# A change to a kernel

A Trainium2 kernel in raw Bass. Each change is traced through the code before it is run; then its result is given, and at the end why.

## The inputs

From the reference program:

~~~python
kernel_name = 'mk_prb_d2_jaxref_r8_6e8930'
~~~

The reference program's inputs, by name, type and shape:

~~~text
L0_attn_x: float32 [4, 512, 128]
L0_attn_wq: float32 [128, 128]
L0_attn_wk: float32 [128, 128]
L0_attn_wv: float32 [128, 128]
L0_attn_wa: float32 [128, 256]
L0_attn_wg: float32 [128, 128]
L0_attn_wo: float32 [128, 128]
L0_attn_rms_scale: float32 [128]
L0_ffn_wqkv: float32 [24, 128]
L0_ffn_w1: float32 [8, 704, 128]
L0_ffn_w2: float32 [8, 128, 352]
L1_attn_A_log: float32 [128, 16]
L1_attn_B_mat: float32 [128, 16]
L1_attn_C_mat: float32 [128, 16]
L1_attn_D_vec: float32 [128]
L1_attn_W_dt: float32 [128, 128]
L1_attn_b_dt: float32 [128]
L1_ffn_router_w: float32 [128, 64]
L1_ffn_router_b: float32 [64]
L1_ffn_w1: float32 [64, 128, 32]
L1_ffn_b1: float32 [64, 32]
L1_ffn_w2: float32 [64, 32, 128]
L1_ffn_b2: float32 [64, 128]
L1_ffn_sw1: float32 [2, 128, 256]
L1_ffn_sb1: float32 [2, 256]
L1_ffn_sw2: float32 [2, 256, 128]
L1_ffn_sb2: float32 [2, 128]
~~~

## The kernel

This version passes the check below. Parts that the changes do not touch are left out, as marked.

~~~python
import math
from contextlib import ExitStack
import concourse.bass as bass
from concourse import mybir
ALU = mybir.AluOpType
ACT = mybir.ActivationFunctionType
AX = mybir.AxisListType.X
F32 = mybir.dt.float32
F32R = mybir.dt.float32r
BF16 = mybir.dt.bfloat16
P = 128
TB = 512
ROUND_TURN = 1.5 * 2.0 ** 10
ROUND_INT = 1.5 * 2.0 ** 23
V_RMS, V_D, V_BDT, V_SB2, V_SB1, V_B1 = 0, 1, 2, 3, 5, 9
N_VEC = 25
class Chain:
    def __init__(self, eng, sem, at=0):
        self.eng, self.sem, self.base, self.n = eng, sem, at, 0
    def __call__(self, ins):
        ins.then_inc(self.sem, 1)
        self.n += 1
        self.wait()
    def wait(self):
        self.eng.wait_ge(self.sem, self.base + self.n)
def program(nc, x, wq, wk, wv, wa, wg, wo, rms_scale, wqkv, w1, w2, A_log, B_mat, C_mat, D_vec, W_dt, b_dt,
            router_w, router_b, rw1, rb1, rw2, rb2, sw1, sb1, sw2, sb2, out):
    NB, T, D = x.shape
    NTOK = NB * T
    NT = NTOK // P
    TPB = TB // P
    E0, F2, _ = w1.shape
    F = F2 // 2
    FT = [(s, min(P, F - s)) for s in range(0, F, P)]
    NF = len(FT)
    E1, _, H1 = rw1.shape
    GE = P // H1
    NG = E1 // GE
    NS = A_log.shape[1]
    ES, _, HS = sw1.shape
    NSH = ES * HS // P
    LN_EPS, RMS_EPS = 1e-5, 1e-6
    TOPK = 2
    ROW = D + 2
    NTILE = NTOK * TOPK // P + E0 - 1
    XRING, ORING, TRING = 14, 4, 3
    H0_BANKS, X_BANK, H_BANK, O_BANK, ATT_BANK = ((0, 1), (2, 3)), 4, 5, 6, 7
# ... lines 48 to 52 left out
    slots = nc.dram_tensor("slots", (NTILE * P, ROW), F32).ap()
    parts = nc.dram_tensor("parts", (NTOK * TOPK + NTILE * P, D), F32).ap()
    with ExitStack() as ctx:
        def sb(name, shape, dt=F32):
            return ctx.enter_context(nc.sbuf_tensor(name, shape, dt))
# ... lines 58 to 64 stand in the diff
        turn_raw = sb("turn_raw", [P, 2, P])
        turn_hi = sb("turn_hi", [P, 2, P], F32R)
        turn_lo = sb("turn_lo", [P, 2, P], F32R)
        rout_raw = sb("rout_raw", [P, E1])
# ... lines 69 to 78 stand in the diff
        sb2_sum = sb("sb2_sum", [P, 1])
        ssm_raw = sb("ssm_raw", [P, 3, NS])
        ssm_a = sb("ssm_a", [P, NS])
        ssm_cb = sb("ssm_cb", [P, NS])
        def here():
            return (nc.sbuf_base + 31) // 32 * 32
        def over(base, limit):
            offset = base
            def place(name, shape, dt=F32):
                nonlocal offset
                t = nc.alloc_sbuf_tensor_at(name, shape, dt, offset=offset)
                offset += (math.prod(shape[1:]) * 4 + 31) // 32 * 32
                assert offset <= limit, (name, offset, limit)
# ... lines 92 to 98 stand in the diff
        loaded = over(base, nc.sbuf_base)
        x_tile = [loaded(f"x_tile_{r}", [P, ROW]) for r in range(XRING)]
        base = here()
# ... lines 102 to 109 left out
        t_out = [in_tiles(f"t_out_{r}", [P, P]) for r in range(ORING)]
        base = here()
# ... lines 112 to 124 stand in the diff
        score0 = sb("score0", [P, NT, E0])
        fill = sb("fill", [P, ROW])
        numbers = sb("numbers", [P, NTILE], mybir.dt.int32)
        spare = sb("spare", [P, NTILE])
        part = sb("part", [P, NTILE], mybir.dt.uint32)
        per_e = sb("per_e", [P, 5, E0])
        per_t = sb("per_t", [P, 4, NT])
        to_slot = [sb(f"to_slot_{k}", [P, NT], mybir.dt.uint32) for k in range(TOPK)]
        counts = sb("counts", [1, 2, NTILE])
# ... lines 134 to 146 stand in the diff
        w_out = sb("w_out", [P, E0, NF, P])
        later = over(base, nc.sbuf_base)
# ... lines 149 to 153 left out
        base = here()
# ... lines 155 to 158 left out
        first = over(base, nc.sbuf_base)
        rows = [first(f"rows_{k}", [P, NT, ROW]) for k in range(TOPK)]
        proj_hi = first("proj_hi", [P, 6, P], F32R)
        proj_lo = first("proj_lo", [P, 6, P], F32R)
        wo_sb = first("wo_sb", [P, P])
# ... lines 164 to 174 left out
        ps = [psum[:, n, :] for n in range(8)]
        x_in = [sem(f"x_in{b}") for b in range(NB)]
        turn_in, proj_in, late_in = sem("turn_in"), sem("proj_in"), sem("late_in")
# ... lines 178 to 192 left out
        fill_ready, slots_filled, pads_ready = sem("fill_ready"), sem("slots_filled"), sem("pads_ready")
        chosen_ready, ranked, slots_ready = sem("chosen_ready"), sem("ranked"), sem("slots_ready")
        tile_e_ready, rows_doubled, scattered = sem("tile_e_ready"), sem("rows_doubled"), sem("scattered")
        x_tile_in = [sem(f"x_tile_in{r}") for r in range(XRING)]
        x_turned, x_hi_ready, x_lo_ready = sem("x_turned"), sem("x_hi_ready"), sem("x_lo_ready")
        h0_made, sil_ready, gated, h_turned = sem("h0_made"), sem("sil_ready"), sem("gated"), sem("h_turned")
        part_ready = sem("part_ready")
# ... lines 200 to 206 stand in the diff
        logits_made, r1_arg, r1_exp = sem("logits_made"), sem("r1_arg"), sem("r1_exp")
# ... lines 208 to 214 left out
        def product(pe, acc, w_hi, w_lo, m_hi, m_lo):
            pe.matmul(acc, w_hi, m_hi, start=True, stop=False)
            pe.matmul(acc, w_lo, m_hi, start=False, stop=False)
            return pe.matmul(acc, w_hi, m_lo, start=False, stop=True)
        def blk(buf, b):
            return buf[:, b * TB:(b + 1) * TB]
# ... lines 221 to 233 stand in the diff
        GSTEPS = GPI * NBLK
# ... lines 235 to 240 left out
        A = {n: a[:, :] for n, a in at.items()}
        block = ctx.enter_context(nc.Block())
        @block.sync
        def _(sp):
# ... lines 245 to 264 left out
            sp.dma_start(turn_raw[0:3 * E0, 0, :], wqkv).then_inc(turn_in, 16)
            sp.dma_start(turn_raw[:, 1, :], W_dt).then_inc(turn_in, 16)
            sp.dma_start(vec_raw[V_RMS:V_RMS + 1, :], row(rms_scale)).then_inc(turn_in, 16)
            sp.dma_start(vec_raw[V_D:V_D + 1, :], row(D_vec)).then_inc(turn_in, 16)
            sp.dma_start(vec_raw[V_BDT:V_BDT + 1, :], row(b_dt)).then_inc(turn_in, 16)
            sp.dma_start(vec_raw[V_SB2:V_SB2 + ES, :], sb2).then_inc(turn_in, 16)
# ... lines 271 to 275 left out
            for n, w in enumerate((wk, wv, None, None, wg, wq)):
                if w is not None:
                    sp.dma_start(proj_raw[:, n, :], w).then_inc(proj_in, 16)
# ... lines 279 to 294 stand in the diff
            load_group(0, 0)
# ... lines 296 to 305 stand in the diff
            for b in range(NB):
                sp.dma_start(both[:, b * TPB:(b + 1) * TPB, :, :].rearrange("p c k d -> p c (k d)"),
                             parts_v[:, b * TPB:(b + 1) * TPB, :]).then_inc(both_in[b], 16)
            with sp.Fori(0, NG // GPI - 1) as i:
                for j in range(GPI):
                    sp.wait_ge(g_split, i * GPI + j + 1)
                    load_group_w1(i * GPI + GPI + j, j)
                for j in range(GPI):
                    sp.wait_ge(g_out, i * GSTEPS + (j + 1) * NBLK)
                    load_group_w2(i * GPI + GPI + j, j)
            for b in range(NB):
                sp.wait_ge(x2_ready, b + 1)
# ... lines 318 to 321 left out
        def _(pool):
            own = Chain(pool, pool_own)
            own(pool.memset(ident[:, :], 0.0))
            own(pool.affine_select(out=ident[:, :], in_=ident[:, :], compare_op=ALU.not_equal, fill=1.0,
                                   base=0, pattern=[[-1, P]], channel_multiplier=1))
# ... lines 327 to 334 left out
            own(pool.affine_select(out=lower[:, :], in_=lower[:, :], compare_op=ALU.is_gt, fill=0.0,
                                   base=0, pattern=[[1, P]], channel_multiplier=-1))
# ... lines 337 to 348 left out
            for e in range(E0):
                pool.wait_ge(e_copied, 2 * e + 1)
                split(e_t[e % 2][:, :], w_hi[:, e, :], w_lo[:, e, :])
                pool.nop().then_inc(e_split, 1)
# ... lines 353 to 355 left out
                if e == 3:
# ... lines 357 to 359 left out
                    pool.nop().then_inc(pads_ready, 1)
            pool.wait_ge(slots_ready, 1)
            pool.wait_ge(slots_filled, 16)
            for t in range(NT):
                for k in range(TOPK):
# ... lines 365 to 370 stand in the diff
                own(pool.affine_select(out=sel_v, in_=sel_v, compare_op=ALU.not_equal, fill=1.0,
                                       base=-first, pattern=[[-1, E1], [0, H1]], channel_multiplier=1))
            pool.wait_ge(late_in, 16 * 8)
            split(rout_raw[:, :], rout_hi[:, :], rout_lo[:, :])
            split(sw1_raw[:, :, :], sw1_hi[:, :, :], sw1_lo[:, :, :])
            own(pool.tensor_tensor(ssm_cb[:, :], ssm_raw[:, 1, :], ssm_raw[:, 2, :], ALU.mult))
            pool.nop().then_inc(weights_split, 1)
            def split_group(j):
                split(g_raw1[j][:, :, :].rearrange("p e h -> p (e h)"), g_hi[j][:, :], g_lo[j][:, :])
                own(pool.tensor_copy(sel_now[j][:, :], sel[:, j * P:(j + 1) * P]))
                pool.nop().then_inc(g_split, 1)
# ... lines 382 to 395 stand in the diff
            for b in range(POOL_LOGS):
                pool.wait_ge(sp_exp, b + 1)
                e, _, p = softplus_bufs[b]
# ... lines 399 to 404 left out
                pool.nop().then_inc(sp_poly, 1)
# ... lines 406 to 429 left out
        def _(act):
# ... lines 431 to 440 left out
            for b in range(NBLK):
                act.wait_ge(turned, b + 1)
                act.activation(blk(xn_hi, b), ps[b][:, :], ACT.Copy).then_inc(hi_ready, 1)
            def copy_expert(e):
# ... lines 445 to 448 left out
                act.nop().then_inc(e_copied, 1)
                act.wait_ge(e_turned, 2 * e + 2)
                own(act.activation(w_out[:, e, 0:2, :], ps[5][:, 0:2 * P].rearrange("p (c d) -> p c d", d=P),
                                   ACT.Copy))
                own(act.activation(w_out[0:FT[2][1], e, 2, :], ps[5][0:FT[2][1], 2 * P:3 * P], ACT.Copy))
                act.nop().then_inc(e_copied, 1)
            act.wait_ge(consts_ready, 2)
            copy_expert(0)
# ... lines 457 to 463 stand in the diff
            act.activation(pair[:, :, :], pair[:, :, :], ACT.Exp).then_inc(r0_exp, 1)
# ... lines 465 to 473 left out
            for b in range(NBLK):
                act.wait_ge(turned, NBLK + b + 1)
                act.activation(blk(xr_hi, b), ps[1 + b][:, :], ACT.Identity,
                               scale=vec_t[:, V_RMS:V_RMS + 1]).then_inc(hi_ready, 1)
# ... lines 478 to 523 stand in the diff
                    act.wait_ge(h0_made, n - TRING + 1)
                act.activation(xt_hi[n % TRING][:, :], ps[X_BANK][:, 0:P], ACT.Copy).then_inc(x_hi_ready, 1)
            def tile_silu(n):
# ... lines 527 to 529 left out
                act.activation(t_sil[n % 2][:, :], ps[H0_BANKS[n % 2][0]][:, 0:F], ACT.Silu).then_inc(sil_ready, 1)
            def copy_hidden(n):
# ... lines 532 to 534 left out
                act.activation(t_hid_t[n % 2][:, :], ps[H_BANK][:, 0:NF * P], ACT.Copy).then_inc(h_copied, 1)
            def weigh_out(n):
                act.wait_ge(o_made, n + 1)
                if n >= ORING:
# ... lines 539 to 546 stand in the diff
                if n + 2 < NTILE:
                    copy_x(n + 2)
                if 0 <= n - 2 < NTILE:
# ... lines 550 to 558 stand in the diff
            act.activation(warm[:, 0:1], half_pi[:, :], ACT.Sqrt)
            act.wait_ge(var_ready, 3)
            act.activation(nrm[:, 1, :], nrm[:, 0, :], ACT.Sqrt).then_inc(root_ready, 1)
            act.activation(warm[:, 1:2], half_pi[:, :], ACT.Exp)
            for b in range(NBLK):
                act.wait_ge(turned, 2 * NBLK + b + 1)
                own(act.activation(blk(u_t, b), ps[b][:, :], ACT.Copy))
                act.activation(blk(xn_hi, b), blk(u_t, b), ACT.Copy).then_inc(hi_ready, 1)
            for b in range(NBLK):
                act.wait_ge(dt_made, b + 1)
                own(act.activation(blk(dt_t, b), ps[4 + b][:, :], ACT.Identity, bias=vec_t[:, V_BDT:V_BDT + 1]))
                act.nop().then_inc(dt_left, 1)
# ... lines 571 to 575 left out
            for c in range(NSH * NBLK):
                k, tb = divmod(c, NBLK)
                if c == NBLK:
# ... lines 579 to 585 left out
                    for b in range(NBLK):
                        e, l, _ = softplus_bufs[b]
# ... lines 588 to 618 left out
        def _(dve):
# ... lines 620 to 640 left out
            for t in range(NT):
                dve.tensor_scalar(rows[0][:, t, 0:D], res[:, t, :], mv[:, t, 0:1], nrm[:, 2, t:t + 1],
                                  ALU.subtract, ALU.mult).then_inc(tok_ready, 1)
# ... lines 644 to 650 left out
            dve.nop().then_inc(small_copied, 1)
            for b in range(NBLK):
                dve.wait_ge(hi_ready, b + 1)
                dve.tensor_tensor(blk(xn_lo, b), ps[b][:, :], blk(xn_hi, b).bitcast(F32), ALU.subtract
                                  ).then_inc(lo_ready, 1)
# ... lines 656 to 662 stand in the diff
                return a[:, :, None, :].to_broadcast([P, NT, E0, E0])
# ... lines 664 to 666 left out
            lg, ex, den, chosen = (rsm[:, n, :, :] for n in range(4))
# ... lines 668 to 670 left out
            dve.nop().then_inc(r0_arg, 1)
            dve.wait_ge(root_ready, 2)
            own(dve.reciprocal(nrm[:, 5, :], nrm[:, 4, :]))
            dve.nop().then_inc(rms_ready, 1)
# ... lines 675 to 680 left out
            best, rest = den, chosen
# ... lines 682 to 732 left out
            dve.nop().then_inc(slots_ready, 1)
# ... lines 734 to 738 left out
            dve.nop().then_inc(tile_e_ready, 1)
            for b in range(NBLK):
# ... lines 741 to 808 stand in the diff
                                  ALU.subtract).then_inc(x_lo_ready, 1)
                dve.tensor_tensor(part[:, n:n + 1], x_tile[n % XRING][:, D + 1:D + 2], spare[:, n:n + 1], ALU.max
                                  ).then_inc(part_ready, 1)
            def gate(n):
                dve.wait_ge(sil_ready, n + 1)
                if n >= TRING:
                    dve.wait_ge(h_turned, n - TRING + 1)
# ... lines 816 to 832 stand in the diff
                for k in range(TOPK):
                    own(dve.tensor_tensor(r, r, both[:, b * TPB:(b + 1) * TPB, k, :], ALU.add))
                for t in range(b * TPB, (b + 1) * TPB):
                    dve.bn_stats(stats[:, t, :], res[:, t, :]).then_inc(dve_own, 1)
# ... lines 837 to 881 left out
            dve.nop().then_inc(cw_ready, 1)
            def split_cw(b):
                dve.wait_ge(cw_turned, b + 1)
                own(dve.tensor_copy(blk(cw_hl, b), ps[b % 2][:, :]))
                low = cw_hl[E1:P, b * TB:(b + 1) * TB]
                own(dve.tensor_tensor(low, ps[b % 2][E1:P, :], low.bitcast(F32), ALU.subtract))
# ... lines 888 to 894 stand in the diff
                own(dve.tensor_scalar(mask[:, :], e[:, :], 2.0 ** -6, None, ALU.is_lt))
                own(dve.copy_predicated(l[:, :], mask[:, :].bitcast(mybir.dt.uint32), p[:, :]))
                own(dve.scalar_tensor_tensor(blk(dt_t, b), blk(dt_t, b), 0.0, l[:, :], ALU.max, ALU.add))
                own(dve.tensor_tensor(blk(win_t, b), blk(dt_t, b), blk(u_t, b), ALU.mult))
                dve.nop().then_inc(win_ready, 1)
            for b in range(NBLK):
                split_cw(b)
            for b in range(POOL_LOGS, NBLK):
                e, _, p = softplus_bufs[b]
# ... lines 904 to 942 left out
        def _(pe):
# ... lines 944 to 955 left out
            def turn_expert(e):
# ... lines 957 to 960 left out
                for half in range(2):
                    for n, (f0, m) in enumerate(FT):
                        ins = pe.transpose(ps[6 + half][:, f0:f0 + m], e_raw1[j][0:m, half * NF + n, :],
                                           ident[0:m, 0:m])
                ins.then_inc(e_turned, 1)
                for n, (f0, m) in enumerate(FT):
                    ins = pe.transpose(ps[5][0:m, n * P:(n + 1) * P], e_raw2[j][:, f0:f0 + m], ident[:, :])
# ... lines 968 to 975 left out
            for t in range(NT):
                pe.wait_ge(qkv_t_copied, t // TPB + 1)
                ins = pe.transpose(ps[0][:, t * 3 * E0:(t + 1) * 3 * E0], qkv_t[:, t * P:(t + 1) * P],
                                   ident[0:3 * E0, 0:3 * E0])
            ins.then_inc(qkv_made, 1)
# ... lines 981 to 987 left out
            pe.matmul(ps[0][:, 0:P], lower[:, :], chosen, start=True, stop=True)
# ... lines 989 to 1029 stand in the diff
                pe.wait_ge(x_tile_in[n % XRING], 16 * (n // XRING + 1))
                if n >= 1:
                    pe.wait_ge(x_lo_ready, n)
                pe.transpose(ps[X_BANK][:, 0:P], x_tile[n % XRING][:, 0:D], ident[:, :]).then_inc(x_turned, 1)
            def hidden(n):
# ... lines 1035 to 1038 left out
                half = [slice(0, F), slice(F, F2)]
# ... lines 1040 to 1046 left out
                for c in range(2):
                    ins = pe.matmul(acc[c], xt_lo[n % TRING][:, :], w_hi[:, e, half[c]].rearrange("p a f -> p (a f)"),
                                    start=False, stop=True)
                ins.then_inc(h0_made, 1)
            def turn_hidden(n):
# ... lines 1052 to 1054 left out
                for c in range(NF):
                    ins = pe.transpose(ps[H_BANK][:, c * P:(c + 1) * P], t_hid[n % TRING][:, c * P:(c + 1) * P],
                                       ident[:, :])
                ins.then_inc(h_turned, 1)
            def output(n):
                e = expert_of(n)
                pe.wait_ge(h_copied, n + 1)
                if n >= 1:
                    pe.wait_ge(o_out, n)
                for c in range(NF):
                    ins = pe.matmul(ps[O_BANK][:, 0:P], t_hid_t[n % 2][:, c * P:(c + 1) * P],
                                    w_out[:, e, c, :].rearrange("p a d -> p (a d)"),
                                    start=(c == 0), stop=(c == NF - 1))
                ins.then_inc(o_made, 1)
            pe.wait_ge(e_copied, 2 * E0)
# ... lines 1070 to 1079 stand in the diff
                    hidden(n)
                if n + 2 < NTILE:
                    turn_x(n + 2)
                if 0 <= n - 2 < NTILE:
# ... lines 1084 to 1092 stand in the diff
            for b in range(NBLK):
                pe.wait_ge(hi_ready, 2 * NBLK + b + 1)
                pe.wait_ge(lo_ready, 2 * NBLK + b + 1)
                product(pe, ps[b][0:E1, :], rout_hi[:, :], rout_lo[:, :], blk(xn_hi, b), blk(xn_lo, b)
# ... lines 1097 to 1099 left out
            for b in range(NBLK):
                pe.wait_ge(lg_biased, b + 1)
                for n in range(TPB):
                    t = b * TPB + n
                    ins = pe.transpose(ps[t // 8][:, (t % 8) * E1:(t % 8 + 1) * E1],
# ... lines 1105 to 1209 left out
~~~

## The check

Each version is built for the chip and then run in the instruction-level simulator with its race detector on. The run must end, and the outputs must be finite and agree with the reference within bounds. A version can fail by a data race, a semaphore race, a deadlock, NaN or inf, wrong values, a read of memory that it has not written, or a refusal by the build. The simulator fills memory that was never written with NaN and refuses most reads of bytes that still belong to an earlier tile. The race detector takes semaphore waits and drains, with what follows from them, as order. Queue order serves between TensorE's matmuls and transposes, except in the row-tile case below; on another engine it does not order a compute instruction's write after an earlier compute instruction's read, whatever the distance. It also counts as data races, when nothing orders them, two engines on one PSUM bank and 32-partition quadrant, reads included; two matmuls from different row tiles of one tiling mode into one bank and quadrant; and two Pool instructions in which different Q7 cores both read or both write the same 16 partitions, the cores being counted from each operand's start partition. A wait on an engine's compute instruction covers its earlier compute instructions. Most reads of SBUF or PSUM bytes last written under another tensor's name are refused, padding included.

## Change 1, to the kernel above

~~~diff
--- before.py
+++ after.py
@@ -58,7 +58,6 @@
         def sem(name):
             return ctx.enter_context(nc.semaphore(name))
         ident = sb("ident", [P, P])
-        sel = sb("sel", [P, NG * P], BF16)
         ones = sb("ones", [P, TB])
         half_pi = sb("half_pi", [P, 1])
         warm = sb("warm", [P, 3])
@@ -69,10 +68,6 @@
         rout_hi = sb("rout_hi", [P, E1], F32R)
         rout_lo = sb("rout_lo", [P, E1], F32R)
         rbias = sb("rbias", [E1, 1])
-        sw1_raw = sb("sw1_raw", [P, ES, HS])
-        sw1_hi = sb("sw1_hi", [P, ES, HS], F32R)
-        sw1_lo = sb("sw1_lo", [P, ES, HS], F32R)
-        sw2_sb = sb("sw2_sb", [P, NSH, P])
         b2_sb = sb("b2_sb", [E1, P])
         vec_raw = sb("vec_raw", [N_VEC, P])
         vec_t = sb("vec_t", [P, N_VEC])
@@ -92,7 +87,10 @@
                 return t
             return place
         res = sb("res", [P, NT, P])
+        base = here()
         xn_tok = sb("xn_tok", [P, NT, P])
+        held = over(base, nc.sbuf_base)
+        kept = [held(f"kept_{n}", [P, TB]) for n in range(4)]
         base = here()
         xr_tok = sb("xr_tok", [P, NT, P])
         qkv_t = over(base, nc.sbuf_base)("qkv_t", [3 * E0, NTOK])
@@ -112,13 +110,23 @@
         xr_hi = sb("xr_hi", [P, NTOK], F32R)
         xr_lo = sb("xr_lo", [P, NTOK], F32R)
         both = over(base, nc.sbuf_base)("both", [P, NT, TOPK, P])
+        turning = over(base, nc.sbuf_base)
+        turn_k = [turning(f"turn_k_{r}", [P, TB]) for r in range(2)]
+        turn_th = [turning(f"turn_th_{r}", [P, TB]) for r in range(2)]
+        turn_sin, turn_cos, turn_two = (turning(f"turn_{n}", [P, TB]) for n in ("sin", "cos", "two"))
+        theta_mask = turning("theta_mask", [P, TB])
         stats = sb("stats", [P, NT, 6])
         mv = sb("mv", [P, NT, 2])
         nrm = sb("nrm", [P, 6, NT])
         qkv = sb("qkv", [P, NT, 3 * E0])
+        base = here()
         pair = sb("pair", [P, NT, E0 * E0])
+        held = over(base, nc.sbuf_base)
+        kept += [held(f"kept_{n}", [P, TB]) for n in range(4, 6)]
         base = here()
         pair2 = sb("pair2", [P, NT, E0 * E0])
+        held = over(base, nc.sbuf_base)
+        kept += [held(f"kept_{n}", [P, TB]) for n in range(6, 8)]
         proj_raw = over(base, nc.sbuf_base)("proj_raw", [P, 6, P])
         rsm = sb("rsm", [P, 4, NT, E0])
         rrow = sb("rrow", [P, 3, NT])
@@ -134,13 +142,24 @@
         above = sb("above", [1, NTILE, E0])
         tile_e = sb("tile_e", [1, NTILE], mybir.dt.int32)
         base = here()
-        at_all = sb("at_all", [P, 13, TB])
+        at_all = sb("at_all", [P, 12, TB])
         at = {n: at_all[:, i, :] for i, n in enumerate((
-            "k", "kv", "ar", "ai", "sq", "m2", "mag", "decay", "theta", "neg", "q", "s0", "s1"))}
+            "k", "kv", "ar", "ai", "sq", "m2", "mag", "decay", "neg", "q", "s0", "s1"))}
+        kept = [a[:, :] for a in kept] + list(at.values())
+        held = {n: kept[i * NB:(i + 1) * NB] for i, n in enumerate(("kv", "q", "ar", "ai", "decay"))}
         staged = over(base, nc.sbuf_base)
         e_raw1 = [staged(f"e_raw1_{j}", [P, 2 * NF, P]) for j in range(2)]
         e_raw2 = [staged(f"e_raw2_{j}", [P, F]) for j in range(2)]
         e_t = [staged(f"e_t_{j}", [P, F2]) for j in range(2)]
+        base = here()
+        for_front = sb("for_front", [P, 6, TB])
+        front = [[for_front[:, 3 * r + n, :] for n in range(3)] for r in range(2)]
+        shared = over(base, nc.sbuf_base)
+        sw1_raw = shared("sw1_raw", [P, ES, HS])
+        sw1_hi = shared("sw1_hi", [P, ES, HS], F32R)
+        sw1_lo = shared("sw1_lo", [P, ES, HS], F32R)
+        sw2_sb = shared("sw2_sb", [P, NSH, P])
+        sel = nc.alloc_sbuf_tensor_at("sel", [P, NG * P], BF16, offset=base + 4 * TB * 4)
         base = here()
         w_hi = sb("w_hi", [P, E0, F2], F32R)
         w_lo = sb("w_lo", [P, E0, F2], F32R)
@@ -200,7 +219,8 @@
         h_copied, o_made, o_out = sem("h_copied"), sem("o_made"), sem("o_out")
         o_sent = [sem(f"o_sent{r}") for r in range(ORING)]
         both_in = [sem(f"both_in{b}") for b in range(NB)]
-        att_pe, att_act, att_dve = sem("att_pe"), sem("att_act"), sem("att_dve")
+        fr_pe, fr_act, fr_dve = sem("fr_pe"), sem("fr_act"), sem("fr_dve")
+        back_pe, back_act, back_dve = sem("back_pe"), sem("back_act"), sem("back_dve")
         dt_made, dt_left, sp_exp, sp_log = sem("dt_made"), sem("dt_left"), sem("sp_exp"), sem("sp_log")
         sp_poly, win_ready = sem("sp_poly"), sem("win_ready")
         lg_made, lg_biased = sem("lg_made"), sem("lg_biased")
@@ -221,13 +241,19 @@
         act_passed, pool_passed = sem("act_passed"), sem("pool_passed")
         NBLK = NB
         STEPS = 24
-        N_ATT_PE, N_ATT_ACT, N_ATT_DVE = 7, 16, 29
-        AHEAD_STEPS = 34
-        att_steps = [(i, s) for i in range(NB) for s in range(STEPS)]
+        PAIRS = [(b, b + 1) for b in range(0, NB, 2)]
+        def numbered(stages):
+            order = [(name, b) for pair_ in PAIRS for stage in stages for b in pair_ for name in stage]
+            return {what: n + 1 for n, what in enumerate(order)}
+        FR_PE = numbered((("k", "v", "ar", "ai", "g", "q"),))
+        FR_ACT = numbered((("k", "ar", "ar2", "ai", "ai2", "abs"), ("silu",), ("sqrt",), ("sigmoid", "arctan")))
+        FR_DVE = numbered((("kv",), ("m2", "clamp"), ("den", "inv0", "inv1", "tan"), ("q",), ("neg", "sign"),
+                           ("th0", "th1", "whole", "rest")))
+        FR_BANK = {n: 2 + i for i, n in enumerate(("k", "v", "ar", "ai", "g", "q"))}
+        BACK_ACT, BACK_DVE = 5, 15
+        BACK_AT = (-2, 8, 18, 28)
         def beside(n):
-            left = len(att_steps) - AHEAD_STEPS
-            done = [AHEAD_STEPS + left * m // NTILE for m in (n, n + 1)]
-            return att_steps[done[0]:done[1]]
+            return [(b, n - first) for b, first in enumerate(BACK_AT) if 0 <= n - first <= 10]
         CW_STEPS = (4, 4, 5, 5)
         POOL_LOGS = 2
         GPI = 2
@@ -279,16 +305,15 @@
             sp.dma_start(proj_raw[:, 2:4, :], wa.rearrange("d (c h) -> d c h", h=P)).then_inc(proj_in, 16)
             sp.dma_start(wo_sb[:, :], wo).then_inc(proj_in, 16)
             load_expert(1, 1)
-            sp.wait_ge(fill_ready, 1)
-            sp.dma_start(slots.rearrange("(n p) r -> p n r", p=P),
-                         fill[:, None, :].to_broadcast([P, NTILE, ROW])).then_inc(slots_filled, 16)
             for e in range(2, E0):
                 sp.wait_ge(e_turned, 2 * (e - 2) + 2)
                 load_expert(e, e % 2)
+                if e == 5:
+                    sp.wait_ge(fill_ready, 1)
+                    sp.dma_start(slots.rearrange("(n p) r -> p n r", p=P),
+                                 fill[:, None, :].to_broadcast([P, NTILE, ROW])).then_inc(slots_filled, 16)
             sp.dma_start(rout_raw[:, :], router_w).then_inc(late_in, 16)
             sp.dma_start(rbias[:, :], router_b.rearrange("(e a) -> e a", a=1)).then_inc(late_in, 16)
-            sp.dma_start(sw1_raw[:, :, :], sw1.rearrange("e d h -> d e h")).then_inc(late_in, 16)
-            sp.dma_start(sw2_sb[:, :, :], sw2.rearrange("e (c h) d -> h (e c) d", h=P)).then_inc(late_in, 16)
             sp.dma_start(b2_sb[:, :], rb2).then_inc(late_in, 16)
             for n, w in enumerate((A_log, B_mat, C_mat)):
                 sp.dma_start(ssm_raw[:, n, :], w).then_inc(late_in, 16)
@@ -296,10 +321,14 @@
             load_group(1, 1)
             sp.wait_ge(scattered, 16 * NT * TOPK)
             for n in range(NTILE):
+                if n == XRING:
+                    sp.wait_ge(fr_dve, len(FR_DVE))
+                    sp.dma_start(sw1_raw[:, :, :], sw1.rearrange("e d h -> d e h")).then_inc(late_in, 16)
+                    sp.dma_start(sw2_sb[:, :, :], sw2.rearrange("e (c h) d -> h (e c) d", h=P)).then_inc(late_in, 16)
                 if n >= XRING:
                     sp.wait_ge(o_sent[(n - XRING) % ORING], 16 * ((n - XRING) // ORING + 1))
                 sp.dma_start(x_tile[n % XRING][:, :], slots[n * P:(n + 1) * P, :]).then_inc(x_tile_in[n % XRING], 16)
-            sp.wait_ge(att_pe, NB * N_ATT_PE)
+            sp.wait_ge(back_dve, NB * BACK_DVE)
             for r in range(ORING):
                 sp.wait_ge(o_sent[r], 16 * ((NTILE - 1 - r) // ORING + 1))
             parts_v = parts[NTILE * P:NTILE * P + NTOK * TOPK, :].rearrange("(c p k) d -> p c (k d)", p=P, k=TOPK)
@@ -365,6 +394,14 @@
                     pool.indirect_dma_start(
                         out=slots, out_offset=bass.IndirectOffsetOnAxis(ap=to_slot[k][:, t:t + 1], axis=0),
                         in_=rows[k][:, t, :], in_offset=None).then_inc(scattered, 16)
+            def send(n):
+                pool.wait_ge(o_out, n + 1)
+                pool.wait_ge(part_ready, n + 1)
+                pool.indirect_dma_start(
+                    out=parts, out_offset=bass.IndirectOffsetOnAxis(ap=part[:, n:n + 1], axis=0),
+                    in_=t_out[n % ORING][:, :], in_offset=None).then_inc(o_sent[n % ORING], 16)
+            for n in range(NTILE):
+                send(n)
             own(pool.memset(sel[:, :], 0.0))
             sel_v = sel[:, :].rearrange("p (c h) -> p c h", h=H1)
             for first in (0, E1):
@@ -382,14 +419,6 @@
             for j in range(GPI):
                 pool.wait_ge(g_in[j], 16)
                 split_group(j)
-            def send(n):
-                pool.wait_ge(o_out, n + 1)
-                pool.wait_ge(part_ready, n + 1)
-                pool.indirect_dma_start(
-                    out=parts, out_offset=bass.IndirectOffsetOnAxis(ap=part[:, n:n + 1], axis=0),
-                    in_=t_out[n % ORING][:, :], in_offset=None).then_inc(o_sent[n % ORING], 16)
-            for n in range(NTILE):
-                send(n)
             pool.wait_ge(sp_exp, 1)
             for j in range(DECS):
                 own(pool.memset(dec[j][:, :].rearrange("p (b t) -> p b t", t=TB)[:, :, 0:1], 0.0))
@@ -457,7 +486,6 @@
             for b in range(NBLK):
                 act.wait_ge(qkv_t_made, b + 1)
                 act.activation(blk(qkv_t, b), ps[b][0:3 * E0, :], ACT.Copy).then_inc(qkv_t_copied, 1)
-            act.nop().then_inc(att_act, 1)
             copy_expert(1)
             copy_expert(2)
             act.wait_ge(r0_arg, 1)
@@ -478,46 +506,42 @@
             for e in range(5, E0):
                 copy_expert(e)
             act.wait_ge(e_split, E0)
-            def attention(i, s):
-                att = Chain(act, att_act, i * N_ATT_ACT + 1 + att_done(s))
-                bank = ps[ATT_BANK][:, :]
-                def pe_step(n):
-                    act.wait_ge(att_pe, i * N_ATT_PE + n)
-                def dve_step(n):
-                    act.wait_ge(att_dve, i * N_ATT_DVE + 1 + n)
-                if s == 1:
-                    pe_step(1)
-                    att(act.activation(A["k"], bank, ACT.Copy))
-                if s == 5:
-                    pe_step(3)
-                    att(act.activation(A["ar"], bank, ACT.Copy))
-                    att(act.activation(A["sq"], A["ar"], ACT.Square))
-                if s == 7:
-                    pe_step(4)
-                    att(act.activation(A["ai"], bank, ACT.Copy))
-                    att(act.activation(A["m2"], A["ai"], ACT.Square))
-                    att(act.activation(A["neg"], A["ar"], ACT.Abs))
-                if s == 9:
-                    pe_step(5)
-                    dve_step(3)
-                    att(act.activation(A["sq"], bank, ACT.Silu))
-                    att(act.activation(A["mag"], A["m2"], ACT.Sqrt))
-                if s == 11:
-                    pe_step(6)
-                    att(act.activation(A["q"], bank, ACT.Copy))
-                if s == 13:
-                    att(act.activation(A["decay"], A["mag"], ACT.Sigmoid))
-                    dve_step(7)
-                    att(act.activation(A["theta"], A["k"], ACT.Arctan))
-                if s == 17:
-                    dve_step(18)
-                    att(act.activation(A["m2"], A["theta"], ACT.Abs))
-                    att(act.activation(A["mag"], A["theta"], ACT.Sin, scale=math.pi))
-                    att(act.activation(A["k"], A["m2"], ACT.Sin, scale=-math.pi, bias=half_pi[:, 0:1]))
-                    att(act.activation(A["theta"], A["mag"], ACT.Square))
-                    att(act.activation(A["m2"], A["theta"], ACT.Copy, scale=-2.0, bias=1.0))
-            def att_done(s):
-                return sum(n for at_step, n in ((1, 1), (5, 2), (7, 3), (9, 2), (11, 1), (13, 2), (17, 5)) if at_step < s)
+            step = Chain(act, fr_act)
+            for pair_ in PAIRS:
+                for r, b in enumerate(pair_):
+                    t1 = front[r][0]
+                    for name, to in (("k", t1), ("ar", held["ar"][b])):
+                        act.wait_ge(fr_pe, FR_PE[name, b])
+                        if name == "k" and b >= 2:
+                            act.wait_ge(fr_dve, FR_DVE["rest", b - 2])
+                        step(act.activation(to, ps[FR_BANK[name]][:, :], ACT.Copy))
+                    step(act.activation(held["decay"][b], held["ar"][b], ACT.Square))
+                    act.wait_ge(fr_pe, FR_PE["ai", b])
+                    step(act.activation(held["ai"][b], ps[FR_BANK["ai"]][:, :], ACT.Copy))
+                    act.wait_ge(fr_dve, FR_DVE["kv", b])
+                    step(act.activation(t1, held["ai"][b], ACT.Square))
+                    step(act.activation(held["q"][b], held["ar"][b], ACT.Abs))
+                for r, b in enumerate(pair_):
+                    act.wait_ge(fr_pe, FR_PE["g", b])
+                    step(act.activation(front[r][1], ps[FR_BANK["g"]][:, :], ACT.Silu))
+                for r, b in enumerate(pair_):
+                    act.wait_ge(fr_dve, FR_DVE["clamp", b])
+                    step(act.activation(held["decay"][b], front[r][0], ACT.Sqrt))
+                for r, b in enumerate(pair_):
+                    act.wait_ge(fr_dve, FR_DVE["tan", b])
+                    step(act.activation(held["decay"][b], held["decay"][b], ACT.Sigmoid))
+                    step(act.activation(front[r][0], front[r][0], ACT.Arctan))
+            def attention(b, at_step):
+                step = Chain(act, back_act, b * BACK_ACT + 3 * (at_step > 3))
+                th, k = turn_th[b % 2][:, :], turn_k[b % 2][:, :]
+                if at_step == 3:
+                    act.wait_ge(back_dve, b * BACK_DVE + 5)
+                    step(act.activation(turn_cos[:, :], th, ACT.Abs))
+                    step(act.activation(turn_sin[:, :], th, ACT.Sin, scale=math.pi))
+                    step(act.activation(k, turn_cos[:, :], ACT.Sin, scale=-math.pi, bias=half_pi[:, 0:1]))
+                if at_step == 4:
+                    step(act.activation(th, turn_sin[:, :], ACT.Square))
+                    step(act.activation(turn_cos[:, :], th, ACT.Copy, scale=-2.0, bias=1.0))
             def copy_x(n):
                 act.wait_ge(x_turned, n + 1)
                 if n >= TRING:
@@ -539,8 +563,6 @@
                     act.wait_ge(o_sent[n % ORING], 16 * (n // ORING))
                 act.activation(t_out[n % ORING][:, :], ps[O_BANK][:, 0:P], ACT.Copy,
                                scale=x_tile[n % XRING][:, D:D + 1]).then_inc(o_out, 1)
-            for i, s in att_steps[:AHEAD_STEPS]:
-                attention(i, s)
             for n in range(-2, NTILE + 3):
                 if 0 <= n - 1 < NTILE:
                     tile_silu(n - 1)
@@ -550,9 +572,8 @@
                     copy_hidden(n - 2)
                 if n >= 3:
                     weigh_out(n - 3)
-                if 0 <= n < NTILE:
-                    for i, s in beside(n):
-                        attention(i, s)
+                for b, at_step in beside(n):
+                    attention(b, at_step)
             act.wait_ge(late_in, 16 * 8)
             own(act.activation(ssm_a[:, :], ssm_raw[:, 0, :], ACT.Exp))
             own(act.activation(ssm_a[:, :], ssm_a[:, :], ACT.Copy, scale=-1.0))
@@ -656,7 +677,6 @@
             dve.wait_ge(qkv_made, 1)
             own(dve.tensor_copy(qkv[:, :, :].rearrange("p t c -> p (t c)"), ps[0][:, 0:NT * 3 * E0]))
             dve.nop().then_inc(qkv_copied, 1)
-            dve.nop().then_inc(att_dve, 1)
             def over_e(a):
                 return a[:, :, :, None].to_broadcast([P, NT, E0, E0])
             def over_j(a):
@@ -741,68 +761,71 @@
                 dve.wait_ge(hi_ready, NBLK + b + 1)
                 dve.scalar_tensor_tensor(blk(xr_lo, b), ps[1 + b][:, :], vec_t[:, V_RMS:V_RMS + 1],
                                          blk(xr_hi, b).bitcast(F32), ALU.mult, ALU.subtract).then_inc(lo_ready, 1)
-            def attention(i, s):
-                att = Chain(dve, att_dve, i * N_ATT_DVE + 1 + att_done(s))
-                bank = ps[ATT_BANK][:, :]
-                def pe_step(n):
-                    dve.wait_ge(att_pe, i * N_ATT_PE + n)
-                def act_step(n):
-                    dve.wait_ge(att_act, i * N_ATT_ACT + 1 + n)
-                if s == 3:
-                    pe_step(2)
-                    act_step(1)
-                    att(dve.tensor_tensor(A["kv"], bank, A["k"], ALU.mult))
-                if s == 8:
-                    act_step(5)
-                    att(dve.tensor_tensor(A["m2"], A["m2"], A["sq"], ALU.add))
-                    att(dve.tensor_scalar(A["m2"], A["m2"], 2.0 ** -110, 2.0 ** 117, ALU.max, ALU.min))
-                if s == 11:
-                    act_step(8)
-                    att(dve.tensor_tensor(A["k"], A["neg"], A["mag"], ALU.add))
-                    att(dve.reciprocal(A["m2"][:, 0:TB // 2], A["k"][:, 0:TB // 2]))
-                if s == 12:
-                    att(dve.reciprocal(A["m2"][:, TB // 2:TB], A["k"][:, TB // 2:TB]))
-                    att(dve.tensor_tensor(A["k"], A["ai"], A["m2"], ALU.mult))
-                if s == 13:
-                    att(dve.tensor_scalar(A["neg"], A["ar"], 0.0, -2.0, ALU.is_lt, ALU.mult))
-                    att(dve.tensor_scalar(A["m2"], A["neg"], 1.0, 1.0 / math.pi, ALU.add, ALU.mult))
-                if s == 14:
-                    act_step(11)
-                    att(dve.tensor_tensor(A["theta"], A["theta"], A["m2"], ALU.mult))
-                    att(dve.scalar_tensor_tensor(A["theta"], A["neg"], -0.25, A["theta"], ALU.mult, ALU.add))
-                    att(dve.tensor_scalar(A["ar"], A["theta"], ROUND_TURN, ROUND_TURN, ALU.add, ALU.subtract))
-                    att(dve.tensor_tensor(A["ai"], A["theta"], A["ar"], ALU.subtract))
-                if s == 15:
-                    att(dve.tensor_tensor_scan(A["k"], ones[:, :], A["ar"], 0.0, ALU.mult, ALU.add))
-                    att(dve.tensor_tensor_scan(A["theta"], ones[:, :], A["ai"], 0.0, ALU.mult, ALU.add))
-                if s == 16:
-                    att(dve.tensor_scalar(A["ar"], A["k"], ROUND_INT, ROUND_INT, ALU.add, ALU.subtract))
-                    att(dve.tensor_tensor(A["k"], A["k"], A["ar"], ALU.subtract))
-                    att(dve.tensor_tensor(A["theta"], A["k"], A["theta"], ALU.add))
-                if s == 17:
-                    act_step(9)
-                    att(dve.tensor_tensor(A["q"], A["q"], A["sq"], ALU.mult))
-                if s == 18:
-                    act_step(16)
-                    att(dve.scalar_tensor_tensor(A["neg"], A["mag"], 2.0, A["k"], ALU.mult, ALU.mult))
-                    att(dve.tensor_tensor(A["k"], A["kv"], A["m2"], ALU.mult))
-                if s == 19:
-                    att(dve.tensor_tensor(A["mag"], A["kv"], A["neg"], ALU.mult))
-                    att(dve.tensor_tensor_scan(A["ai"], A["decay"], A["mag"], 0.0, ALU.mult, ALU.add))
-                if s == 20:
-                    att(dve.tensor_tensor_scan(A["ar"], A["decay"], A["k"], 0.0, ALU.mult, ALU.add))
-                    att(dve.tensor_tensor(A["ar"], A["ar"], A["m2"], ALU.mult))
-                if s == 21:
-                    att(dve.tensor_tensor(A["ai"], A["ai"], A["neg"], ALU.mult))
-                    att(dve.tensor_tensor(A["ar"], A["ar"], A["ai"], ALU.add))
-                    att(dve.tensor_tensor(A["kv"], A["ar"], A["q"], ALU.mult))
-                if s == 23:
-                    pe_step(7)
-                    r = res[:, i * TPB:(i + 1) * TPB, :].rearrange("p t d -> p (t d)")
-                    att(dve.tensor_tensor(r, r, bank, ALU.add))
-            def att_done(s):
-                return sum(n for at_step, n in ((3, 1), (8, 2), (11, 2), (12, 2), (13, 2), (14, 4), (15, 2), (16, 3),
-                                                (17, 1), (18, 2), (19, 2), (20, 2), (21, 3), (23, 1)) if at_step < s)
+            step = Chain(dve, fr_dve)
+            half = [slice(0, TB // 2), slice(TB // 2, TB)]
+            for pair_ in PAIRS:
+                for r, b in enumerate(pair_):
+                    dve.wait_ge(fr_pe, FR_PE["v", b])
+                    dve.wait_ge(fr_act, FR_ACT["k", b])
+                    step(dve.tensor_tensor(held["kv"][b], ps[FR_BANK["v"]][:, :], front[r][0], ALU.mult))
+                for r, b in enumerate(pair_):
+                    t1 = front[r][0]
+                    dve.wait_ge(fr_act, FR_ACT["ai2", b])
+                    step(dve.tensor_tensor(t1, t1, held["decay"][b], ALU.add))
+                    step(dve.tensor_scalar(t1, t1, 2.0 ** -110, 2.0 ** 117, ALU.max, ALU.min))
+                for r, b in enumerate(pair_):
+                    t1, _, t3 = front[r]
+                    dve.wait_ge(fr_act, FR_ACT["sqrt", b])
+                    step(dve.tensor_tensor(t3, held["q"][b], held["decay"][b], ALU.add))
+                    for h in half:
+                        step(dve.reciprocal(t1[:, h], t3[:, h]))
+                    step(dve.tensor_tensor(t1, held["ai"][b], t1, ALU.mult))
+                for r, b in enumerate(pair_):
+                    dve.wait_ge(fr_pe, FR_PE["q", b])
+                    step(dve.tensor_tensor(held["q"][b], ps[FR_BANK["q"]][:, :], front[r][1], ALU.mult))
+                for r, b in enumerate(pair_):
+                    _, t2, t3 = front[r]
+                    step(dve.tensor_scalar(t2, held["ar"][b], 0.0, -2.0, ALU.is_lt, ALU.mult))
+                    step(dve.tensor_scalar(t3, t2, 1.0, 1.0 / math.pi, ALU.add, ALU.mult))
+                for r, b in enumerate(pair_):
+                    t1, t2, t3 = front[r]
+                    dve.wait_ge(fr_act, FR_ACT["arctan", b])
+                    step(dve.tensor_tensor(t1, t1, t3, ALU.mult))
+                    step(dve.scalar_tensor_tensor(t1, t2, -0.25, t1, ALU.mult, ALU.add))
+                    step(dve.tensor_scalar(held["ar"][b], t1, ROUND_TURN, ROUND_TURN, ALU.add, ALU.subtract))
+                    step(dve.tensor_tensor(held["ai"][b], t1, held["ar"][b], ALU.subtract))
+            def attention(b, at_step):
+                done = (0, 1, 2, 5, 5, 5, 7, 9, 11, 14, 14)
+                step = Chain(dve, back_dve, b * BACK_DVE + done[at_step])
+                th, k = turn_th[b % 2][:, :], turn_k[b % 2][:, :]
+                kv, q, ar, ai, decay = (held[n][b] for n in ("kv", "q", "ar", "ai", "decay"))
+                sin, cos, two = turn_sin[:, :], turn_cos[:, :], turn_two[:, :]
+                if at_step == 0:
+                    step(dve.tensor_tensor_scan(k, ones[:, :], ar, 0.0, ALU.mult, ALU.add))
+                if at_step == 1:
+                    step(dve.tensor_tensor_scan(th, ones[:, :], ai, 0.0, ALU.mult, ALU.add))
+                if at_step == 2:
+                    step(dve.tensor_scalar(ar, k, ROUND_INT, ROUND_INT, ALU.add, ALU.subtract))
+                    step(dve.tensor_tensor(k, k, ar, ALU.subtract))
+                    step(dve.tensor_tensor(th, k, th, ALU.add))
+                if at_step == 5:
+                    dve.wait_ge(back_act, b * BACK_ACT + 5)
+                    step(dve.scalar_tensor_tensor(two, sin, 2.0, k, ALU.mult, ALU.mult))
+                    step(dve.tensor_tensor(k, kv, cos, ALU.mult))
+                if at_step == 6:
+                    step(dve.tensor_tensor(sin, kv, two, ALU.mult))
+                    step(dve.tensor_tensor_scan(ai, decay, sin, 0.0, ALU.mult, ALU.add))
+                if at_step == 7:
+                    step(dve.tensor_tensor_scan(ar, decay, k, 0.0, ALU.mult, ALU.add))
+                    step(dve.tensor_tensor(ar, ar, cos, ALU.mult))
+                if at_step == 8:
+                    step(dve.tensor_tensor(ai, ai, two, ALU.mult))
+                    step(dve.tensor_tensor(ar, ar, ai, ALU.add))
+                    step(dve.tensor_tensor(kv, ar, q, ALU.mult))
+                if at_step == 10:
+                    dve.wait_ge(back_pe, b + 1)
+                    r = res[:, b * TPB:(b + 1) * TPB, :].rearrange("p t d -> p (t d)")
+                    step(dve.tensor_tensor(r, r, ps[ATT_BANK][:, :], ALU.add))
             def split_x(n):
                 dve.wait_ge(x_hi_ready, n + 1)
                 dve.tensor_tensor(xt_lo[n % TRING][:, :], ps[X_BANK][:, 0:P], xt_hi[n % TRING][:, :].bitcast(F32),
@@ -816,17 +839,14 @@
                 dve.tensor_tensor(t_hid[n % TRING][:, 0:F], t_sil[n % 2][:, :], ps[H0_BANKS[n % 2][1]][:, 0:F],
                                   ALU.mult
                                   ).then_inc(gated, 1)
-            for i, s in att_steps[:AHEAD_STEPS]:
-                attention(i, s)
             for n in range(-2, NTILE + 1):
                 if n + 2 < NTILE:
                     split_x(n + 2)
                 if 0 <= n - 1 < NTILE:
                     gate(n - 1)
-                if 0 <= n < NTILE:
-                    for i, s in beside(n):
-                        attention(i, s)
-            dve.wait_ge(att_dve, NB * N_ATT_DVE + 1)
+                for b, at_step in beside(n):
+                    attention(b, at_step)
+            dve.wait_ge(back_dve, NB * BACK_DVE)
             for b in range(NBLK):
                 dve.wait_ge(both_in[b], 16)
                 r = res[:, b * TPB:(b + 1) * TPB, :]
@@ -888,7 +908,7 @@
                 dve.nop().then_inc(cw_split, 1)
             def softplus(b):
                 e, l, p = softplus_bufs[b]
-                mask = at["theta"]
+                mask = theta_mask
                 dve.wait_ge(sp_log, b + 1)
                 if b < POOL_LOGS:
                     dve.wait_ge(sp_poly, b + 1)
@@ -989,41 +1009,18 @@
             pe.matmul(ps[0][:, P:2 * P], ones[:, 0:P], chosen, start=True, stop=True).then_inc(ranked, 1)
             turn_expert(6)
             turn_expert(7)
-            def attention(i, s):
-                bank = ps[ATT_BANK]
-                def project(n):
-                    product(pe, bank[:, :], proj_hi[:, n, :], proj_lo[:, n, :],
-                            xr_hi[:, i * TB:(i + 1) * TB], xr_lo[:, i * TB:(i + 1) * TB]).then_inc(att_pe, 1)
-                def act_step(n):
-                    pe.wait_ge(att_act, i * N_ATT_ACT + 1 + n)
-                def dve_step(n):
-                    pe.wait_ge(att_dve, i * N_ATT_DVE + 1 + n)
-                if s == 0:
-                    act_step(0)
-                    dve_step(0)
-                    project(0)
-                if s == 2:
-                    act_step(1)
-                    project(1)
-                if s == 4:
-                    dve_step(1)
-                    project(2)
-                if s == 6:
-                    act_step(2)
-                    project(3)
-                if s == 8:
-                    act_step(4)
-                    project(4)
-                if s == 10:
-                    act_step(7)
-                    project(5)
-                if s == 22:
-                    act_step(9)
-                    dve_step(28)
+            def project(b, n, name, left_by, left):
+                if b > 0:
+                    pe.wait_ge(left_by, left[b - 1])
+                product(pe, ps[FR_BANK[name]][:, :], proj_hi[:, n, :], proj_lo[:, n, :], blk(xr_hi, b), blk(xr_lo, b)
+                        ).then_inc(fr_pe, 1)
+            def attention(b, at_step):
+                if at_step == 9:
+                    pe.wait_ge(back_dve, b * BACK_DVE + 14)
                     for n in range(TPB):
-                        ins = pe.matmul(bank[:, n * P:(n + 1) * P], at["kv"][:, n * P:(n + 1) * P], wo_sb[:, :],
-                                        start=True, stop=True)
-                    ins.then_inc(att_pe, 1)
+                        ins = pe.matmul(ps[ATT_BANK][:, n * P:(n + 1) * P], held["kv"][b][:, n * P:(n + 1) * P],
+                                        wo_sb[:, :], start=True, stop=True)
+                    ins.then_inc(back_pe, 1)
             def expert_of(n):
                 return bass.ds(pe.value_load(tile_e[0:1, n:n + 1], min_val=0, max_val=E0 - 1), 1)
             def turn_x(n):
@@ -1070,10 +1067,17 @@
             pe.wait_ge(weights_split, 1)
             pe.wait_ge(hi_ready, 2 * NBLK)
             pe.wait_ge(lo_ready, 2 * NBLK)
-            for i, s in att_steps[:AHEAD_STEPS]:
-                attention(i, s)
+            for pair_ in PAIRS:
+                for b in pair_:
+                    project(b, 0, "k", fr_act, [FR_ACT["k", c] for c in range(NB)])
+                    project(b, 1, "v", fr_dve, [FR_DVE["kv", c] for c in range(NB)])
+                    project(b, 2, "ar", fr_act, [FR_ACT["ar", c] for c in range(NB)])
+                    project(b, 3, "ai", fr_act, [FR_ACT["ai", c] for c in range(NB)])
+                    project(b, 4, "g", fr_act, [FR_ACT["silu", c] for c in range(NB)])
+                    project(b, 5, "q", fr_dve, [FR_DVE["q", c] for c in range(NB)])
             pe.wait_ge(e_split, E0)
             pe.wait_ge(tile_e_ready, 1)
+            pe.wait_ge(fr_dve, len(FR_DVE))
             pe.wait_ge(pads_ready, 1)
             for n in range(-2, NTILE + 3):
                 if 0 <= n < NTILE:
@@ -1084,9 +1088,8 @@
                     turn_hidden(n - 2)
                 if n >= 3:
                     output(n - 3)
-                if 0 <= n < NTILE:
-                    for i, s in beside(n):
-                        attention(i, s)
+                for b, at_step in beside(n):
+                    attention(b, at_step)
             turn_tiles(xn_tok, 0, 2 * NT)
             pe.wait_ge(weights_split, 2)
             pe.wait_ge(late_in, 16 * 8)
~~~

### Trace

1. Hunks in order.
   - Lines 58 and 69: `sel`, `sw1_raw/hi/lo` and `sw2_sb` lose their own space.
   - Line 92: `kept_0..3` over `xn_tok`.
   - Line 112: `turn_k`, `turn_th`, `turn_sin/cos/two` and `theta_mask` over `xr_hi/xr_lo`; `kept_4..5` over `pair`, `kept_6..7` over `pair2` (also under `proj_raw`).
   - Line 134: `at_all` goes from 13 to 12 rows; `held` maps kv, q, ar, ai, decay; new `for_front`; the shared weights and `sel` lie over it.
   - Lines 200 and 221: `fr_*` and `back_*` replace `att_*`; numbering tables; banks 2 to 7 for the front.
   - Lines 279 and 296: the fill DMA moves to `e == 5`, the sw loads to `n == XRING`; the `both` load waits on `back_dve`.
   - Lines 365 and 382: Pool's sends move before `sel` and the splits.
   - Lines 457 to 558 (ACT), 656 to 832 and 888 (DVE), 989 to 1092 (PE): attention becomes a front, before the tiles, and a back, beside them.

2. Sizes. `PAIRS`, `BACK_AT` and TB=512 give NB=4, NTOK=2048 and NT=16, if T is 512, as `NBLK = NB` requires. `t // 8` with `(t % 8) * E1` in a 512-column bank gives E1=64. The row indices 3, 5, 9, 25 give ES=2, NSH=4 and NG=16, so HS=256. `kept_0..3` take 8192 bytes and `xn_tok` has 16·512=8192. `pair` and `pair2` have 16·64·4=4096 each, two rows each. `turning` places eight rows, 16384 bytes, as `xr_hi` plus `xr_lo`. `shared` takes 4·2048=8192. `sel` is 16·128·2=4096 at offset 8192, ending at 12288, the end of `for_front`; the unchecked placement does not reach `w_hi`. The total falls by 2048 bytes (12288 added; 4096+8192+2048 removed).

3. Do the names match? `kept` is 8 plus 12 at rows, 20 = 5·4. So kv is `kept_0..3`, q is `kept_4..7`, and ar, ai, decay are at rows 0-3, 4-7, 8-11. Every (name, b) has its own row. Softplus's mask moves to `theta_mask`, since theta is gone. `softplus_bufs` is left out; three buffers for four blocks is 12, which fits the remaining rows.

4. Front numbering. `FR_ACT` per pair: k, ar, ar2, ai, ai2, abs for b then b+1; silu twice; sqrt twice; sigmoid, arctan per b. ACT's code issues exactly that. `FR_DVE` per b has 1+2+4+1+2+4=14, and DVE's seven loops issue them stage by stage; the total is 56. PE's six projections follow `FR_PE`. Each chain starts at 0.

5. Can the front deadlock? PE issues k0..q0, then k1 waits for ACT k0, v1 for DVE kv0, g1 for silu0, q1 for DVE q0. ACT runs k0, ar0, ar2, ai0, waits kv0 (needs only v0 and k0), ai2, abs; then block 1 likewise; then silu0, which releases g1, and silu1. DVE clamps, ACT sqrt0, sqrt1; DVE den..tan; ACT sigmoid and arctan; DVE q0 needs PE q0, already issued, and releases q1. The second pair's ACT k2 waits `rest` of block 0, which needs no pair-two work. No cycle.

6. Front data. t1: ACT k written, kv read; ai2 overwrites it after the wait on kv; m2 and clamp on DVE; sqrt reads after clamp; inv overwrites after the wait on sqrt; arctan after tan. decay: ar2 is read by m2 before sqrt overwrites; den reads before sigmoid, ordered by tan. t2: silu precedes sqrt on ACT, so the sqrt wait covers q's read. Block 2's silu overwrites t2 after ACT's earlier wait on `rest` 0, which follows th1's read. The arithmetic matches the old steps, with |ar| held in q.

7. PSUM in the front. Do banks 2 to 7 still have readers? `pe.wait_ge(e_copied, 2 * E0)` comes before the front and covers ACT's expert copies; `hi_ready` and `lo_ready` at 2·NBLK cover banks 1 to 4. The removed `att` nops only marked earlier ACT and DVE copies, which these later waits cover. Each rewrite waits on its bank's reader of the preceding block. Before the tiles, `pe.wait_ge(fr_dve, len(FR_DVE))` stands ahead of `turn_x(0)`; the last DVE entries waited for the last arctan, so ACT is done too.

8. Overlays at the front's start. `xn_tok` under kv: DVE's write waits on `fr_pe`, later than PE's transposes of it. `proj_raw` under `kept_6..7`: PE waited `weights_split` 1, and ACT's abs comes after a PE wait. DVE's own use of `pair` precedes kv, on which ACT waits before abs. `at_all` over the staged experts: `act.wait_ge(e_split, E0)` precedes the front. Other readers of `xn_tok` in left-out lines cannot be seen.

9. Back counters. `done` is 0,1,2,5,5,5,7,9,11,14,14; steps issue 1,1,3,0,0,2,2,2,3,0,1 = 15. ACT issues 3 and 2 = 5. At n=8, `beside` gives (0,10) then (1,0): DVE reaches 15, then starts at base 15. The last is b=3, step 10 at n=38; NTILE=32+7=39 and DVE's range ends at 39.

10. Back data. `turning` overwrites `xr_hi`: DVE has waited `fr_pe` q of block 3, the last projection. ACT step 3 waits b·15+5, past all block b-1 uses of `turn_sin` and `turn_cos`. DVE step 5 waits ACT's fifth. PE step 9 waits 14, past DVE's earlier read of bank 7 and after kv is written. DVE step 10 waits `back_pe`. The formulas correspond one for one.

11. Can the back deadlock? PE round n needs DVE of round n-1 at most (`x_lo_ready` n+2, `gate(n-2)`). ACT round n needs PE round n. DVE step 5 in round n+1 needs ACT step 4 of round n; DVE step 10 needs PE of the round before. All dependencies move forward.

12. Pool and SP reorder. Sends need `o_out` and `part_ready`; the tiles need `weights_split` 1 and `pads_ready`, both met before. `weights_split` 2 is waited after PE's tile loop, and SP's `g_split` waits after its tile loads. late_in: six early DMAs plus two at n=14 make 8, and printed waits are for 128. SP's wait for `fr_dve` 56 needs no tile. The fill at `e == 5` waits `e_turned` 8, expert 3 turned, while Pool first needs `slots_filled` after its expert loop. PE, ACT and loads of experts do not wait for it in printed lines.

13. Does `sel` or `sw1_raw` hit live front bytes? The sw DMA waits all of `fr_dve`, which follows every ACT access. Pool's memset of `sel` follows waits on `o_out` NTILE and `part_ready` NTILE, after ACT's and DVE's front. `sel` is wholly memset before its reads, and sw1 is DMA-written under its name.

14. End overlays. `both` waits `back_dve` 60, which follows all turn accesses, ACT's included. The mask is written by DVE after its own chained reads of all `both`, and is wholly written before use. `xn_tok` is needed anew by `turn_tiles(xn_tok, 0, 2 * NT)`; its new write must follow DVE's 60, and PE's kv reads were covered by `back_pe`.

15. Weighing. No fault is found in the printed lines. The riskiest access is Pool's and SP's reuse of `for_front`, closed by `sp.wait_ge(fr_dve, len(FR_DVE))` and the `o_out` and `part_ready` waits. The remaining doubt lies in left-out lines (early `late_in` waits, `xn_tok` readers, `softplus_bufs`). The forecast is a pass.

Verdict before the run: it passes the check (chance of passing: 86 in 100).

### Result

The version passed the check.

## Why change 1 passed

A near version deadlocked:

~~~text
DeadlockException: Deadlock detected!
simulate(): machine quiescent with 5 timeline(s) still parked — deadlock:
  Core 0: DVE waits for an instruction of its own.
  The program has branches, so an instruction said to be still to come may never run.
  Core 0: DVE is stuck at I-2828 (EventSemaphore, just before kernel.py:831): back_dve (Sem185) is 45 and must be >= 46. DVE I-2835 (TensorTensor, kernel.py:828) would add 1, but comes 5 instructions after this wait, on the same engine; 14 more instructions would add to it.
[cut]
~~~

From that version to this one:

~~~diff
--- before.py
+++ after.py
@@ -252,5 +252,5 @@
         FR_BANK = {n: 2 + i for i, n in enumerate(("k", "v", "ar", "ai", "g", "q"))}
         BACK_ACT, BACK_DVE = 5, 15
-        BACK_AT = (0, 10, 20, 29)
+        BACK_AT = (-2, 8, 18, 28)
         def beside(n):
             return [(b, n - first) for b, first in enumerate(BACK_AT) if 0 <= n - first <= 10]
~~~

The easiest place to break is where two blocks share a round of the tile loop. Each ACT and DVE step waits on its engine's own running count: DVE's `Chain(dve, back_dve, b * BACK_DVE + done[at_step])` starts at a base that assumes that all 15 increments of each earlier block are already issued. Steps run 0 to 10, so each block spans 11 rounds. With `BACK_AT = (-2, 8, 18, 28)` successive blocks share exactly one round (8, 18, 28), and `beside` lists the lower block first: (0, 10) and then (1, 0) at n=8. DVE issues the fifteenth increment before the next base counts from it.

The near version used `(0, 10, 20, 29)`. At n=29 `beside` gives (2, 9) and (3, 0). DVE has issued 30+14=44; block 3's first scan makes 45, while its chain waits for 3·15+1=46. Block 2's missing increment, `step(dve.tensor_tensor(r, r, ps[ATT_BANK][:, :], ALU.add))`, belongs to n=30, behind that wait. The message says just this: `back_dve` is 45 and must be >= 46, and I-2835 (TensorTensor, kernel.py:828), which is that add by the line numbers of its hunk, comes after the wait on the same engine. The deciding rule comes from the code and the message: an in-order engine cannot reach an increment behind its own wait.

The last block ends at n=38, inside DVE's range to 39.

On a chip. No chip run of this version is shown, and a pass in the simulator leaves that open.

The trace in hindsight. The forecast was right. Step 9 decided it: it counted 15 increments per block and checked that at n=8 "DVE reaches 15, then starts at base 15", the exact property the near version lost; the shared rounds 18 and 28 follow the same order. Step 4 is false in "DVE's seven loops": the front has six per pair, for kv, m2, den, q, neg and th0; its 14 per block and 56 in all are right. Steps 8, 12 and 15 left doubts about unseen lines (`xn_tok` readers, early `late_in` waits, `softplus_bufs`); the pass settles them for the simulator only. Step 3's count of softplus rows was a guess.

To carry over. When interleaved blocks share a running semaphore count with computed bases, list the rounds where two blocks meet and check that the earlier block's last increment is issued before the later block's first wait on that engine.
